# A change to a kernel

A Trainium2 kernel in raw Bass. Each change is traced through the code before it is run; then its result is given, and at the end why.

## The inputs

The reference program's inputs, by name, type and shape:

~~~text
L0_attn_x: float32 [16, 256, 128]
L0_attn_context: float32 [2, 256, 96]
L0_attn_Wq: float32 [128, 1024]
L0_attn_Wk: float32 [96, 1024]
L0_attn_Wv: float32 [96, 1024]
L0_attn_Wout: float32 [1024, 128]
L0_attn_bout: float32 [128]
L0_ffn_gate_w: float32 [8, 128]
L0_ffn_gate_b: float32 [8]
L0_ffn_expert_bias: float32 [8]
L0_ffn_w1: float32 [8, 128, 512]
L0_ffn_b1: float32 [8, 512]
L0_ffn_w2: float32 [8, 512, 128]
L0_ffn_b2: float32 [8, 128]
~~~

## The kernel

This version passes the check below. Parts that the changes do not touch are left out, as marked.

~~~python
import concourse.bass as bass
from concourse import mybir
from contextlib import ExitStack
P = 128
EPS = 1e-05
def macaron_kernel(nc, x, context, Wq, Wk, Wv, Wout, bout, gate_w, gate_b, expert_bias, w1, b1, w2, b2, out):
    fp32, f32r, i32, bf16, fp16 = (mybir.dt.float32, mybir.dt.float32r, mybir.dt.int32, mybir.dt.bfloat16,
                                   mybir.dt.float16)
    ALU = mybir.AluOpType
    ACT = mybir.ActivationFunctionType
    AX = mybir.AxisListType
    ds = bass.ds
    N = x.shape[0] * x.shape[1]
    D = x.shape[2]
    T = N // P
# ... lines 16 to 18 left out
    H = Wq.shape[1] // D
    SCALE = float(D) ** -0.5
    SHARPEN = 1.5
    E, F = w1.shape[0], w1.shape[2]
    FC = F // P
    SLOTS = T + E - 1
    G = 4
    NG = T // G
    CH = 8
    NCH = T // CH
    HALF = T // 2
    ROW = D + 3
    SHIFT, RSTD, ID = D, D + 1, D + 2
    R = 12
# ... lines 33 to 37 left out
    REGION = T + 1
# ... lines 39 to 42 left out
    with ctx:
        def sb(name, shape, dt, where=ctx):
            return where.enter_context(nc.sbuf_tensor(name, shape, dt))
        def sem(name):
            return ctx.enter_context(nc.semaphore(name))
        ROWS = sb("rows", [P, T, ROW], fp32)
# ... lines 49 to 56 left out
        XNT = sb("xnT_or_oT", [P, G * P], fp32)
        XS = sb("slot_rows", [P, R, ROW], fp32)
        IDN = sb("ident", [P, P], fp32)
        BEFORE = sb("before", [P, P], bf16)
        ONES = sb("ones", [P, P], bf16)
        FILL = sb("fill", [P, ROW], fp32)
        NHALF = sb("nhalf", [P, CH], fp32)
        GWT = sb("gate_wT", [P, E], fp32)
# ... lines 65 to 67 left out
        TIDX = sb("tile_index", [P, SLOTS], fp32)
# ... lines 69 to 73 left out
        LG = sb("logits", [P, G, E], fp32)
        MX = sb("row_max", [P, G], fp32)
        OH = [sb(f"onehot{k}", [P, E, 1 + G], bf16) for k in range(2)]
        BASE = sb("region_base", [P, E, G], bf16)
        BASER = sb("region_row", [P, E], fp32)
# ... lines 79 to 82 left out
        CNTI = sb("counts_int", [P, 2, E], i32)
        TAIL = sb("region_tail", [P, E], i32)
        ET = sb("expert_of_tile", [P, SLOTS], i32)
        TB = sb("block_of_tile", [P, SLOTS], i32)
# ... lines 87 to 92 stand in the diff
        SU = sb("row_sum", [P, 4], fp32)
        RI = sb("row_inv", [P, 4], fp32)
        with ExitStack() as prep:
            WQR = sb("wq", [P, H, D], fp32, prep)
            WKR = sb("wk", [C, H, D], fp32, prep)
            WVR = sb("wv", [C, H, D], fp32, prep)
# ... lines 99 to 110 left out
            OHA = sb("onehot_first", [P, T, E], bf16, prep)
# ... lines 112 to 124 left out
            ISF = sb("row_of_slot_f", [P, 3, SLOTS], fp32, prep)
            WRAW = sb("w_raw", [P, E, F], fp32, prep)
        with ExitStack() as ffn:
            B1 = sb("b1", [P, E, F], fp32, ffn)
            B2 = sb("b2", [P, E, D], fp32, ffn)
# ... lines 130 to 146 left out
        BK = [ctx.enter_context(nc.psum_tensor(f"bank{i}", [P, 512], fp32)) for i in range(8)]
# ... lines 148 to 158 left out
        m_ps, vw_ps = sem("m_ps"), sem("vw_ps")
# ... lines 160 to 175 left out
        x2_T, x2T_kept, x2_logits = sem("x2_T"), sem("x2T_kept"), sem("x2_logits")
        onehot_step, onehot_ready, sum_ready = sem("onehot_step"), sem("onehot_ready"), sem("sum_ready")
        rank_ps, ranked, pos_step, pos_ready = sem("rank_ps"), sem("ranked"), sem("pos_step"), sem("pos_ready")
        sorted_rows = [sem(f"sorted_rows{k}") for k in range(2)]
        total_ps = sem("total_ps")
        table_step = [sem(f"table_step{r}") for r in range(2)]
        routed = sem("routed")
        tail_ready, tail_filled = sem("tail_ready"), sem("tail_filled")
        b1_in = sem("b1_in")
        b2_in = sem("b2_in")
# ... lines 186 to 189 left out
        s_xn, s_xT, s_xhi, s_xlo, s_h, s_hb, s_hT, s_hhi, s_hlo, s_y, s_yhi, s_ylo, s_fin, s_xb = (
# ... lines 191 to 196 left out
        scores, neg_max, probs, row_inv, normed = (sem("scores"), sem("neg_max_ready"), sem("probs_ready"),
                                                   sem("row_inv_ready"), sem("probs_normed"))
        pT_ps, pT_hi, pT_lo, av = sem("probsT_ps"), sem("probsT_hi_ready"), sem("probsT_lo_ready"), sem("av_done")
        o_kept, oT_ps, x2_ready = sem("o_kept"), sem("oT_ps"), sem("x2_ready")
        block = ctx.enter_context(nc.Block())
        HG = H * G
        UNITS = NG * HG
        LAG_T, LAG_AV = 3, 8
        XT_BANK, LOGIT_BANK, WT_BANK, WW_BANK = [0, 1], [2, 3], 4, 5
        M_BANK = [6, 6, 6, 1, 6, 1, 6, 1]
# ... lines 207 to 212 stand in the diff
        def unit(u):
            return 0 <= u < UNITS
        def after(n, s, back):
            g = n // HG - back
            return [g] if n % HG == s and 0 <= g < NG else []
        def ahead(n, s):
            return after(n, s, -1)
        def tiles(step, lags):
            for m in range(SLOTS + lags):
                step(m)
# ... lines 223 to 228 left out
        def live(m, lag):
            return 0 <= m - lag < SLOTS
# ... lines 231 to 240 left out
        def fill_tails(eng, experts_):
            eng.wait_ge(tail_ready, 1)
            for e in experts_:
                row = register_of(eng, TAIL[0:1, e:e + 1], E * REGION * P - P)
                eng.dma_start(slots[ds(row, P), :], FILL[:, :]).then_inc(tail_filled, 16)
# ... lines 246 to 250 left out
        def _(sp):
            def load_x(c):
                sp.dma_start(ROWS[:, CH * c:CH * c + CH, 0:D], x_rows[:, CH * c:CH * c + CH, :]).then_inc(x_in[c], 16)
            def load_w1(e):
                sp.dma_start(WRAW[:, e, :], w1[e]).then_inc(w_in[e], 16)
            def load_w2(e):
# ... lines 257 to 267 stand in the diff
                if "q" in names:
                    sp.dma_start(WQR[:, hs, :], Wq.rearrange("d (h q) -> d h q", h=H)[:, hs, :]).then_inc(attw_in[k], 16)
                    sp.dma_start(WOR[:, hs, :], Wout.rearrange("(h p) q -> p h q", h=H)[:, hs, :])\
                        .then_inc(attw_in[k], 16)
                if "k" in names:
                    sp.dma_start(WKR[:, hs, :], Wk.rearrange("c (h q) -> c h q", h=H)[:, hs, :])\
# ... lines 274 to 283 left out
            for c in range(NCH):
                sp.wait_ge(x_shift, c + 1)
                sp.dma_start(xs_rows[:, CH * c:CH * c + CH, :], ROWS[:, CH * c:CH * c + CH, :]).then_inc(xs_out, 16)
            for e in range(E):
# ... lines 288 to 294 stand in the diff
            sp.wait_ge(xs_out, 16 * NCH)
            sp.wait_ge(packed_ready, 1)
            def load_group(g):
                sp.dma_start(ROWS[:, G * g:G * g + G, :],
# ... lines 299 to 302 left out
            for j in range(SLOTS):
                row = register_of(sp, DOFF[0:1, j:j + 1], N)
                wait_rows(sp, 0, j)
                if j:
                    sp.wait_ge(x1_out, 16 * j)
                sp.dma_start(x1[ds(row, P), :], XS[:, j % R, :]).then_inc(x1_out, 16)
                for g in range(NG):
                    if last_tile(g) == j - 1:
                        load_group(g)
            sp.wait_ge(x1_out, 16 * SLOTS)
# ... lines 313 to 336 stand in the diff
        def _(pool):
            pool.memset(ONES[:, :], 1.0).then_inc(consts_ready, 1)
            pool.memset(IDN[:, :], 0.0).then_inc(memsets, 1)
            pool.memset(NHALF[:, :], -0.5).then_inc(memsets, 1)
            pool.wait_ge(memsets, 1)
            pool.affine_select(out=IDN[:, :], in_=IDN[:, :], compare_op=ALU.not_equal, fill=1.0, base=0,
                               pattern=[[-1, P]], channel_multiplier=1).then_inc(consts_ready, 1)
# ... lines 344 to 349 stand in the diff
            pool.wait_ge(memsets, 4)
            pool.affine_select(out=BEFORE[:, :], in_=BEFORE[:, :], compare_op=ALU.is_ge, fill=1.0, base=0,
# ... lines 352 to 367 left out
            for c in range(NCH):
                own = slice(CH * c, CH * c + CH)
# ... lines 370 to 410 left out
            def x2_power(g):
                own = slice(G * g, G * g + G)
                pool.wait_ge(x2_ve, g + 1)
                apart(pool, pool_passed)
                pool.tensor_tensor(ROWS[:, own, RSTD], ROWS[:, own, RSTD], NHALF[:, 0:G], ALU.pow)\
                    .then_inc(x2_rstd, 1)
            def sort_tile(g, i):
                if i == 0:
                    pool.wait_ge(pos_ready, g + 1)
                    pool.wait_ge(x2_shift, g + 1)
                    apart(pool, pool_passed)
                pool.indirect_dma_start(slots, bass.IndirectOffsetOnAxis(ap=POS[g % 2][:, i:i + 1], axis=0),
                                        ROWS[:, G * g + i, :], None).then_inc(sorted_rows[g % 2], 16)
            def slot(n):
                if n and unit(n - 1):
# ... lines 426 to 428 left out
                    pool.tensor_scalar(PR[:, u % 4, :], PR[:, u % 4, :], RI[:, u % 4:u % 4 + 1], 1.0,
                                       ALU.mult, ALU.mult).then_inc(normed, 1)
                for g in ahead(n, 12):
                    ln_power(g)
                for i in range(G):
                    for g in after(n, 6 + 2 * i, 2):
                        sort_tile(g, i)
                for g in after(n, 28, 1):
                    x2_power(g)
# ... lines 438 to 446 stand in the diff
                    add_low(1, j)
                    wait_rows(pool, 1, j)
                    apart(pool, pool_passed)
# ... lines 450 to 455 stand in the diff
            act.dma_start(GWR[:, :], gate_w).then_inc(small_in, 16)
            act.dma_start(GB[:, :], gate_b.partition_broadcast(P)).then_inc(small_in, 16)
            act.dma_start(EB[:, :], expert_bias.partition_broadcast(P)).then_inc(small_in, 16)
            act.dma_start(CTX[:, :, :], context.rearrange("b m c -> (b m) c").rearrange("(k p) c -> p k c", p=P))\
                .then_inc(ctx_in, 16)
            first = slice(0, H // 2)
            act.dma_start(WKR[:, first, :], Wk.rearrange("c (h q) -> c h q", h=H)[:, first, :]).then_inc(attw_in[0], 16)
            act.dma_start(WVR[:, first, :], Wv.rearrange("c (h q) -> c h q", h=H)[:, first, :]).then_inc(attw_in[0], 16)
            act.dma_start(BO[:, :], bout.rearrange("(d a) -> d a", a=1)).then_inc(bout_in, 16)
            def xT_keep(q):
# ... lines 466 to 468 left out
                act.activation(XTC[q % 2], BK[XT_BANK[q % 2]][:, :], ACT.Copy).then_inc(xT_kept, 1)
# ... lines 470 to 538 left out
            def experts(r):
# ... lines 540 to 546 left out
                def step(m):
# ... lines 548 to 562 left out
                    if live(m, 0):
                        act.wait_ge(s_xT, SLOTS * r + m + 1)
                        if m >= 2:
                            act.wait_ge(s_h, SLOTS * r + m - 1)
# ... lines 567 to 580 stand in the diff
                if unit(n):
                    act.wait_ge(neg_max, n + 1)
                    if n >= 4:
                        act.wait_ge(pT_ps, n - 3)
                    act.activation(PR[:, n % 4, :], BK[n % 2][:, :], ACT.Exp, bias=NM[:, n % 4:n % 4 + 1],
                                   accum_out=SU[:, n % 4:n % 4 + 1]).then_inc(probs, 1)
                if unit(n - LAG_T):
                    u = n - LAG_T
                    act.wait_ge(pT_ps, u + 1)
                    if u == 0:
                        wait_rows(act, 0, SLOTS - 1)
                    if u % G == 0 and u // G >= 2:
                        act.wait_ge(av, G * (u // G) - G)
                    act.activation(PTH[:, (u // G) % 2, :, (u % G) * P:(u % G + 1) * P],
                                   BK[2 + u % 2][:, :].rearrange("p (c q) -> p c q", c=KC), ACT.Copy)\
                        .then_inc(pT_hi, 1)
# ... lines 597 to 605 left out
            def o_evac(g):
                if g == 0:
                    act.wait_ge(bout_in, 16)
                act.wait_ge(av, HG * (g + 1))
                if g:
                    act.wait_ge(x2_logits, g)
                act.activation(XNT[:, :], BK[4 + g % 2][:, :], ACT.Identity, bias=BO[:, 0:1]).then_inc(o_kept, 1)
# ... lines 613 to 622 stand in the diff
            v = nc.vector
            def x_stats(c):
# ... lines 625 to 630 left out
            def x_moments(c):
# ... lines 632 to 636 left out
                own = ROWS[:, CH * c:CH * c + CH, RSTD]
# ... lines 638 to 652 left out
            def pick_rows(hf):
                own = slice(HALF * hf, HALF * hf + HALF)
                wide = lambda b: b[:, :].unsqueeze(1).to_broadcast([P, HALF, E])
                over = lambda b: b.unsqueeze(2).to_broadcast([P, HALF, E])
                lg, chosen = LG0[:, :, :], OHA[:, own, :]
# ... lines 658 to 678 left out
            def split_ranks(hf):
                own = slice(HALF * hf, HALF * hf + HALF)
                done = 5 * hf
                dve.wait_ge(rank0_ps, hf + 1)
                counted = BK[LOGIT_BANK[hf]][:, RANKS0:RANKS0 + E * HALF].rearrange("p (t e) -> p t e", e=E)
# ... lines 684 to 691 left out
                v.tensor_copy(LOF[:, own], RNI[:, 1, :]).then_inc(rank0_step, 1)
# ... lines 693 to 699 left out
            def link(ins, step, count):
                count[0] += 1
# ... lines 702 to 731 stand in the diff
                     step, count)
                link(v.tensor_reduce(SIDX[:, :], SWT[:, :, :], AX.X, ALU.add), step, count)
                link(v.scalar_tensor_tensor(out=SIDX[:, :], in0=HIF[:, :], scalar=1.0 / P, in1=SIDX[:, :],
                                            op0=ALU.mult, op1=ALU.add), step, count)
# ... lines 736 to 743 left out
            def rows_of_slots():
                dve.wait_ge(place_ps, NCH)
                code = BK[PLACE_BANK][:, 0:SLOTS]
                empty, below, row = (ISF[:, i, :] for i in range(3))
                v.tensor_scalar(empty, code, 0.0, float(N), ALU.is_equal, ALU.mult).then_inc(place_step, 1)
                v.tensor_scalar(below, code, 0.0, float(N // 2 - 1), ALU.is_lt, ALU.add).then_inc(place_step, 1)
                dve.wait_ge(place_step, 3)
                v.tensor_tensor(row, code, below, ALU.add).then_inc(place_step, 1)
                dve.wait_ge(place_step, 4)
                v.tensor_tensor(ISLOT[:, :], row, empty, ALU.add).then_inc(islot_ready, 1)
            def packed_rows():
                step, count = table_step[0], table_count[0]
                link(v.tensor_scalar(spare, tiles_of, float(P), None, ALU.mult), step, count)
                link(v.tensor_tensor(spare, spare, total0, ALU.subtract), step, count)
                link(v.tensor_tensor(SEL[:, :, :], SEL[:, :, :], per_tile(spare), ALU.mult), step, count)
                dve.wait_ge(routed, 1)
                link(v.tensor_reduce(ETF[:, :], SEL[:, :, :], AX.X, ALU.add), step, count)
# ... lines 761 to 776 stand in the diff
                                W2HL[:, e, :, 0, :].bitcast(fp32), ALU.subtract).then_inc(w2_lo, 1)
            def head(h):
                dve.wait_ge(m_hi, h + 1)
                v.tensor_tensor(ML[:, h, :], BK[M_BANK[h]][:, :], MH[:, h, :].bitcast(fp32), ALU.subtract)\
# ... lines 781 to 789 left out
            v.tensor_copy(GWT[:, :], BK[VW_BANK[0]][:, 0:E]).then_inc(gate_ready, 1)
# ... lines 791 to 814 left out
            v.scalar_tensor_tensor(out=VAL[:, :], in0=VAL[:, :], scalar=0.0, in1=VAL[:, :], op0=ALU.is_ge,
                                   op1=ALU.add).then_inc(place_step, 1)
# ... lines 817 to 823 left out
            head(5)
            slot_onehots(2)
# ... lines 826 to 832 stand in the diff
            w2_low(1)
            def ln_stats(job, tiles_):
                for i in tiles_:
                    last = v.bn_stats(BN[0][:, i, :], ROWS[:, G * job + i, 0:D])
                if i == G - 1:
                    last.then_inc(ln_bn, 1)
            def ln_moments(job):
# ... lines 840 to 846 left out
                v.tensor_scalar(VE[:, :], MV[:, :, 1], EPS, None, ALU.add).then_inc(ln_ve, 1)
# ... lines 848 to 863 left out
            def experts(r):
                def step(m):
                    if m == 2:
                        dve.wait_ge(b2_in, 16 * (r + 1))
# ... lines 868 to 873 stand in the diff
                        dve.wait_ge(s_h, SLOTS * r + j + 1)
                        if j >= 3:
                            dve.wait_ge(s_hT, SLOTS * r + j - 2)
                        v.tensor_tensor(HB[:, j % 3, :].unsqueeze(1), BK[2 + j % 2][:, :].unsqueeze(1),
                                        B1[:, ds(e, 1), :], ALU.add).then_inc(s_hb, 1)
                        row = XS[:, j % R, 0:D].unsqueeze(1)
                        v.tensor_tensor(row, row, B2[:, ds(e, 1), :], ALU.add).then_inc(s_xb, 1)
                    if live(m, 5):
                        j = m - 5
                        row = XS[:, j % R, 0:D]
                        dve.wait_ge(s_ylo, SLOTS * r + j + 1)
                        dve.wait_ge(s_xb, SLOTS * r + j + 1)
                        v.scalar_tensor_tensor(out=row, in0=BK[6 + j % 2][:, 0:D], scalar=0.5, in1=row,
                                               op0=ALU.mult, op1=ALU.add).then_inc(s_yhi, 1)
                        if j >= CLOSE:
                            dve.wait_ge(s_yhi, SLOTS * r + j + 1)
                            v.tensor_tensor(row, row, YT[:, j % 2, :], ALU.add).then_inc(s_close, 1)
                    if live(m, 3):
                        j = m - 3
                        dve.wait_ge(s_hhi, SLOTS * r + j + 1)
                        v.scalar_tensor_tensor(out=HTL[:, j % 2, :], in0=BK[4 + j % 2][:, :], scalar=0.0,
                                               in1=HTH[:, j % 2, :].bitcast(fp32), op0=ALU.max,
                                               op1=ALU.subtract).then_inc(s_hlo, 1)
                    if live(m, 0):
                        dve.wait_ge(s_xhi, SLOTS * r + m + 1)
                        v.tensor_tensor(XTL[:, m % 2, :], BK[m % 2][:, 0:P], XTH[:, m % 2, :].bitcast(fp32),
                                        ALU.subtract).then_inc(s_xlo, 1)
# ... lines 901 to 906 stand in the diff
                        ln_moments(0)
                    if r == 0 and m == SLOTS + 1:
# ... lines 909 to 920 stand in the diff
                if i == G - 1:
                    last.then_inc(x2_bn, 1)
            def x2_moments(g):
                dve.wait_ge(x2_bn, g + 1)
                for i in range(G):
                    last = v.bn_aggr(ROWS[:, G * g + i, SHIFT:SHIFT + 2], BN[1][:, i, :])
                last.then_inc(x2_agg, 1)
                dve.wait_ge(x2_agg, g + 1)
                own = ROWS[:, G * g:G * g + G, RSTD]
                v.tensor_scalar(own, own, EPS, None, ALU.add).then_inc(x2_ve, 1)
            def x2_shift_of(g):
                dve.wait_ge(x2_rstd, g + 1)
                shift_of(slice(G * g, G * g + G)).then_inc(x2_shift, 1)
            CHAIN = 6
            def onehot(g, steps):
                bias = lambda b: b[:, :].unsqueeze(1).to_broadcast([P, G, E])
                over = lambda b: b.unsqueeze(2).to_broadcast([P, G, E])
                lg = LG[:, :, :]
                k = g % 2
                mine = OH[k]
                for i in steps:
                    if i == 0:
                        dve.wait_ge(x2_logits, g + 1)
                        dve.wait_ge(x2_rstd, g + 1)
# ... lines 945 to 951 stand in the diff
                    elif i == 2:
                        v.tensor_reduce(MX[:, :], lg, AX.X, ALU.max).then_inc(onehot_step, 1)
                    elif i == 3:
                        v.tensor_tensor(lg, lg, over(MX[:, :]), ALU.is_ge).then_inc(onehot_step, 1)
                    elif i == 4:
                        v.tensor_tensor(lg, lg, bias(PREF), ALU.mult).then_inc(onehot_step, 1)
                    elif i == 5:
                        v.tensor_reduce(MX[:, :], lg, AX.X, ALU.max).then_inc(onehot_step, 1)
                    elif i == 6:
                        v.tensor_tensor(mine[:, :, 1:1 + G].rearrange("p e t -> p t e"), lg, over(MX[:, :]),
                                        ALU.is_equal).then_inc(onehot_ready, 1)
                    elif i == 7:
                        dve.wait_ge(onehot_ready, g + 1)
                        with nc.allow_low_precision(reason="whole numbers up to T are exact"):
                            v.tensor_reduce(OH[1 - k][:, :, 0], mine[:, :, :], AX.X, ALU.add)\
                                .then_inc(sum_ready, 1)
            def positions(g, steps):
                k = g % 2
# ... lines 970 to 976 stand in the diff
                        v.tensor_reduce(POSF[:, :], WRK[:, :, :].rearrange("p e t -> p t e"), AX.X, ALU.add)\
                            .then_inc(pos_step, 1)
                    else:
                        dve.wait_ge(pos_step, g + 1)
                        if g >= 2:
                            dve.wait_ge(sorted_rows[k], 16 * G * (g // 2))
                        v.tensor_copy(POS[k][:, :], POSF[:, :]).then_inc(pos_ready, 1)
            def slot(n):
                if unit(n):
                    dve.wait_ge(scores, n + 1)
                    v.tensor_reduce(NM[:, n % 4:n % 4 + 1], BK[n % 2][:, :], AX.X, ALU.max, negate=True)\
                        .then_inc(neg_max, 1)
                if unit(n - LAG_T - 1):
                    u = n - LAG_T - 1
                    dve.wait_ge(pT_hi, u + 1)
# ... lines 992 to 1015 left out
                for g in after(n, 27, 1):
                    x2_moments(g)
                for g in after(n, 30, 1):
                    x2_shift_of(g)
                for i in range(3):
                    for g in after(n, 29 + i, 1):
# ... lines 1022 to 1037 stand in the diff
            def x_transposes(q):
                pe.wait_ge(x_in[q // 2], 16)
# ... lines 1040 to 1047 left out
            def x_gate(q):
                pe.wait_ge(xT_kept, q + 1)
                out_ = BK[LOGIT_BANK[q // G]]
# ... lines 1051 to 1057 left out
            def ranks0(hf):
                pe.wait_ge(picked, hf + 1)
                out_ = BK[LOGIT_BANK[hf]][:, RANKS0:RANKS0 + E * HALF].rearrange("p (t e) -> p t e", e=E)
                own = OHA[:, HALF * hf:HALF * hf + HALF, :]
# ... lines 1062 to 1086 left out
            def three(out_, wh, wl, mh, ml, start, stop):
                pe.matmul(out_, wh, mh, start=start, stop=False)
                pe.matmul(out_, wh, ml, start=False, stop=False)
                return pe.matmul(out_, wl, mh, start=False, stop=stop)
            def xn_transposes(job, bank):
                pe.wait_ge(ln_xn, job + 1)
                for i in range(G):
                    last = pe.transpose(BK[bank][:, i * P:(i + 1) * P], XN[:, i, :], IDN[:, :])
# ... lines 1095 to 1100 stand in the diff
                        j = m - 3
                        pe.wait_ge(s_hb, SLOTS * r + j + 1)
                        for c in range(FC):
                            last = pe.transpose(BK[4 + j % 2][:, c * P:(c + 1) * P], HB[:, j % 3, c * P:(c + 1) * P],
                                                IDN[:, :])
# ... lines 1106 to 1108 left out
                    if live(m, 4):
# ... lines 1110 to 1114 left out
                        for c in range(FC):
                            pe.matmul(BK[6 + j % 2][:, 0:2 * D].rearrange("p (a s d) -> p a s d", a=1, s=2),
                                      HTH[:, j % 2, c * P:(c + 1) * P], W2HL[:, ds(e, 1), c, :, :],
                                      start=(c == 0), stop=False)
# ... lines 1119 to 1124 stand in the diff
                    if live(m, 1):
                        j = m - 1
                        pe.wait_ge(s_xlo, SLOTS * r + j + 1)
                        three(BK[2 + j % 2][:, :].unsqueeze(1), XTH[:, j % 2, :], XTL[:, j % 2, :],
                              W1H[:, ds(e1, 1), :], W1L[:, ds(e1, 1), :], True, True).then_inc(s_h, 1)
                    if r == 0 and m == SLOTS + 2:
# ... lines 1131 to 1136 stand in the diff
            pe.wait_ge(consts_ready, 2)
            x_transposes(0)
            x_transposes(1)
            pe.wait_ge(gw_step, 4)
            pe.transpose(BK[VW_BANK[0]][:, 0:E], GWR[:, :], IDN[0:E, 0:E]).then_inc(gate_ps, 1)
# ... lines 1142 to 1148 left out
            def head_transposes(h):
                if h % (H // 2) == 0:
                    pe.wait_ge(attw_in[2 * h // H], 16 * 4)
# ... lines 1152 to 1212 left out
            def slot(n):
# ... lines 1214 to 1233 left out
                if unit(n - LAG_T):
                    u = n - LAG_T
                    pe.wait_ge(normed, u + 1)
                    if u >= 2:
                        pe.wait_ge(pT_lo, u - 1)
# ... lines 1239 to 1241 left out
                    last.then_inc(pT_ps, 1)
# ... lines 1243 to 1245 left out
                for g in after(n, 14, 1):
                    o_transposes(g)
                for g in after(n, 20, 1):
                    x2_transposes(g)
                for g in after(n, 24, 1):
# ... lines 1251 to 1272 stand in the diff
                pe.wait_ge(onehot_ready, g + 1)
# ... lines 1274 to 1280 stand in the diff
                    pe.matmul(out_[:, :, i:G], ONES[:, :], mine[:, :, i:i + 1].to_broadcast([P, E, G - i]),
                              start=False, stop=False)
                pe.matmul(out_, BEFORE[:, :], mine[:, :, 1:1 + G], start=False, stop=True).then_inc(rank_ps, 1)
            def totals1():
# ... lines 1285 to 1297 stand in the diff
        "L0_ffn_gate_w", "L0_ffn_gate_b", "L0_ffn_expert_bias", "L0_ffn_w1", "L0_ffn_b1", "L0_ffn_w2", "L0_ffn_b2"]
def kernel(**inputs):
# ... lines 1300 to 1314 left out
~~~

## The check

Each version is built for the chip and then run in the instruction-level simulator with its race detector on. The run must end, and the outputs must be finite and agree with the reference within bounds. A version can fail by a data race, a semaphore race, a deadlock, NaN or inf, wrong values, a read of memory that it has not written, or a refusal by the build. The simulator fills memory that was never written with NaN and refuses most reads of bytes that still belong to an earlier tile. The race detector takes semaphore waits and drains, with what follows from them, as order. Queue order serves between TensorE's matmuls and transposes, except in the row-tile case below; on another engine it does not order a compute instruction's write after an earlier compute instruction's read, whatever the distance. It also counts as data races, when nothing orders them, two engines on one PSUM bank and 32-partition quadrant, reads included; two matmuls from different row tiles of one tiling mode into one bank and quadrant; and two Pool instructions in which different Q7 cores both read or both write the same 16 partitions, the cores being counted from each operand's start partition. A wait on an engine's compute instruction covers its earlier compute instructions. Most reads of SBUF or PSUM bytes last written under another tensor's name are refused, padding included.

## Change 1, to the kernel above

~~~diff
--- before.py
+++ after.py
@@ -87,6 +87,8 @@
         ISLOT = sb("row_of_slot", [P, SLOTS], i32)
         DOFF = sb("packed_row_of_tile", [P, SLOTS], i32)
         ETF = sb("tile_f", [P, SLOTS], fp32)
+        CUT = sb("early_ends", [P, 1 + E], fp32)
+        DONE = sb("early_blocks", [P, E + 1], fp32)
         SEL = sb("sel", [P, SLOTS, E], fp32)
         ONF = sb("ones_f", [P, 1], fp32)
         NM = sb("neg_max", [P, 4], fp32)
@@ -207,6 +209,13 @@
         VW_BANK = [7, 7, 7, 0, 7, 0, 7, 0]
         LOGITS, RANKS0, RANKS, TOTALS = 0, P, 0, 64
         TOTAL_BANK, PLACE_BANK, RANK_BANK = 2, 3, 7
+        EARLY_GROUP = NG - 3
+        EARLY = (EARLY_GROUP + 1) * G - (E - 1)
+        LATE = SLOTS - EARLY
+        ROW_STEP, STAT_STEP, LOGIT_STEP, RANK_STEP = 1, 2, 4, 6
+        EARLY_LINKS = 13
+        def router_bank(g, step=0):
+            return (step - 1) % 2 if g == NG - 1 else RANK_BANK
         def rounds(slot):
             for n in range(UNITS + LAG_AV):
                 slot(n)
@@ -257,11 +266,10 @@
                 sp.wait_ge(w1_lo, e + 1)
                 sp.dma_start(WRAW[:, e, :].rearrange("p (c d) -> p c d", c=FC),
                              w2[e].rearrange("(c p) d -> p c d", p=P)).then_inc(w_in[e], 16)
-            def load_biases(r):
+            def load_biases():
                 sp.dma_start(B1[:, :, :], b1.partition_broadcast(P)).then_inc(b1_in, 16)
-                if r == 0:
-                    sp.wait_ge(m_ps, H)
-                    sp.wait_ge(vw_ps, H)
+                sp.wait_ge(m_ps, H)
+                sp.wait_ge(vw_ps, H)
                 sp.dma_start(B2[:, :, :], b2.partition_broadcast(P)).then_inc(b2_in, 16)
             def load_heads(k, names):
                 hs = slice(H // 2 * k, H // 2 * (k + 1))
@@ -288,7 +296,7 @@
                 load_w2(e)
             sp.wait_ge(wT_ps, H)
             sp.wait_ge(ww_ps, H)
-            load_biases(0)
+            load_biases()
             sp.wait_ge(fill_ready, 1)
             sp.dma_start(slots[E * REGION * P:, :].rearrange("(j p) w -> p j w", p=P),
                          FILL[:, :].unsqueeze(1).to_broadcast([P, EMPTY, ROW])).then_inc(tail_filled, 16)
@@ -313,24 +321,31 @@
             for g in range(NG):
                 if last_tile(g) == SLOTS - 1:
                     load_group(g)
-            sp.wait_ge(pT_hi, UNITS)
-            sp.wait_ge(pT_lo, UNITS)
-            sp.wait_ge(av, UNITS)
-            load_biases(1)
-            fill_tails(sp, range(0, E, 2))
-            sp.wait_ge(routed, 2)
-            sp.wait_ge(tail_filled, 16 * (E + 1))
-            for k in range(2):
-                sp.wait_ge(sorted_rows[k], 16 * T // 2)
             def load(m):
-                if not live(m, 0):
-                    return
                 block_ = register_of(sp, TB[0:1, m:m + 1], E * REGION + EMPTY - 1)
                 if m >= R:
                     sp.wait_ge(pool_moved[m % R], 16 * (users(m % R) + m // R))
                 sp.dma_start(XS[:, m % R:m % R + 1, :], slot_tiles[:, ds(block_, 1), :])\
                     .then_inc(slot_in[m % R], 16)
-            tiles(load, 0)
+            sp.wait_ge(routed, 2)
+            for k in range(2):
+                sp.wait_ge(sorted_rows[k], 16 * G * (EARLY_GROUP + 1) // 2)
+            for m in range(R):
+                load(m)
+            sp.wait_ge(scores, UNITS)
+            sp.wait_ge(pT_ps, UNITS)
+            sp.dma_start(B1[:, :, :], b1.partition_broadcast(P)).then_inc(b1_in, 16)
+            sp.wait_ge(av, UNITS - G)
+            sp.dma_start(B2[:, :, :], b2.partition_broadcast(P)).then_inc(b2_in, 16)
+            fill_tails(sp, range(E))
+            for m in range(R, EARLY):
+                load(m)
+            sp.wait_ge(routed, 3)
+            sp.wait_ge(tail_filled, 16 * (E + 1))
+            for k in range(2):
+                sp.wait_ge(sorted_rows[k], 16 * T // 2)
+            for m in range(EARLY, SLOTS):
+                load(m)
             for k in range(R):
                 sp.wait_ge(pool_moved[k], 16 * 2 * users(k))
         @block.gpsimd
@@ -344,6 +359,8 @@
             pool.memset(BEFORE[:, :], 0.0).then_inc(memsets, 1)
             pool.memset(FILL[:, :], 0.0).then_inc(memsets, 1)
             pool.memset(ONF[:, :], 1.0)
+            pool.memset(CUT[:, 0:1], 0.0)
+            pool.memset(DONE[:, E:E + 1], 0.0)
             pool.memset(OH[0][:, :, 0:1], 0.0)
             pool.memset(XS[:, R - 1, :], 0.0)
             pool.iota(ROWS[:, :, ID].bitcast(i32), pattern=[[1, T]], base=0, channel_multiplier=T)
@@ -438,9 +455,6 @@
             rounds(slot)
             for i in range(1, G):
                 sort_tile(NG - 2, i)
-            x2_power(NG - 1)
-            for i in range(G):
-                sort_tile(NG - 1, i)
             def step(m):
                 if live(m, 5):
                     j = m - 5
@@ -450,6 +464,11 @@
                     pool.indirect_dma_start(
                         out_rows, bass.IndirectOffsetOnAxis(ap=XS[:, j % R, ID:ID + 1].bitcast(i32), axis=0),
                         XS[:, j % R, 0:D], None, bounds_check=N - 1, oob_is_err=False).then_inc(pool_moved[j % R], 16)
+                if m == STAT_STEP:
+                    x2_power(NG - 1)
+                if RANK_STEP < m <= RANK_STEP + G // 2:
+                    for i in range(2):
+                        sort_tile(NG - 1, 2 * (m - RANK_STEP - 1) + i)
             tiles(step, 5)
         @block.scalar
         def _(act):
@@ -567,14 +586,18 @@
                         act.activation(XTH[:, m % 2, :], BK[m % 2][:, 0:P], ACT.Copy).then_inc(s_xhi, 1)
                     if live(m, -1):
                         slot_norm(m + 1)
+                    if r == 1 and m == STAT_STEP:
+                        x2T_evac(NG - 1)
                     if r == 0 and m == SLOTS + 1:
                         ln_norm(0, range(G // 2, G))
                     if r == 0 and m == SLOTS + 3:
                         act.wait_ge(s_hb, SLOTS)
                         ln_keep(0, 1)
                 if r == 1:
-                    fill_tails(act, range(1, E, 2))
+                    act.wait_ge(av, UNITS - G)
                 slot_norm(0)
+                if r == 1:
+                    o_evac(NG - 1)
                 tiles(step, 5)
             experts(0)
             def slot(n):
@@ -613,10 +636,8 @@
             def x2T_evac(g):
                 act.wait_ge(x2_T, g + 1)
                 act.wait_ge(oT_ps, g + 1)
-                act.activation(XNT[:, :], BK[7][:, :], ACT.Copy).then_inc(x2T_kept, 1)
+                act.activation(XNT[:, :], BK[router_bank(g, STAT_STEP)][:, :], ACT.Copy).then_inc(x2T_kept, 1)
             rounds(slot)
-            o_evac(NG - 1)
-            x2T_evac(NG - 1)
             experts(1)
         @block.vector
         def _(dve):
@@ -702,30 +723,33 @@
                 ins.then_inc(step, 1)
                 dve.wait_ge(step, count[0])
             tiles_of, ends, starts, spare = (CNT[:, i, :] for i in range(4))
-            per_tile = lambda a: a.unsqueeze(1).to_broadcast([P, SLOTS, E])
+            per_tile = lambda a, n=SLOTS: a.unsqueeze(1).to_broadcast([P, n, E])
             table_count = [[0], [0]]
-            def count_tiles(r, total):
+            def count_tiles(r, total, first, i):
                 step, count = table_step[r], table_count[r]
-                link(v.tensor_scalar(CNTI[:, 0, :], total, float(P - 1), None, ALU.add), step, count)
-                link(v.tensor_scalar(CNTI[:, 1, :], CNTI[:, 0, :], 7, None, ALU.arith_shift_right), step, count)
-                link(v.tensor_copy(tiles_of, CNTI[:, 1, :]), step, count)
+                if i == 0:
+                    link(v.tensor_scalar(CNTI[:, 0, :], total, float(first), None, ALU.add), step, count)
+                elif i == 1:
+                    link(v.tensor_scalar(CNTI[:, 1, :], CNTI[:, 0, :], 7, None, ALU.arith_shift_right), step, count)
+                else:
+                    link(v.tensor_copy(tiles_of, CNTI[:, 1, :]), step, count)
+            def ends_of(r):
                 link(v.tensor_tensor_scan(ends, ONF[:, 0:1].to_broadcast([P, E]), tiles_of, 0.0, ALU.mult, ALU.add),
-                     step, count)
-            def experts_of_tiles(r):
-                step, count = table_step[r], table_count[r]
+                     table_step[r], table_count[r])
+            def experts_of_tiles():
+                step, count = table_step[0], table_count[0]
                 link(v.tensor_tensor(SEL[:, :, :], per_tile(ends), TIDX[:, :].unsqueeze(2).to_broadcast([P, SLOTS, E]),
                                      ALU.is_le), step, count)
                 link(v.tensor_reduce(ETF[:, :], SEL[:, :, :], AX.X, ALU.add), step, count)
-                ins = v.tensor_scalar(ET[:, :], ETF[:, :], float(E - 1), None, ALU.min)
-                if r == 0:
-                    ins.then_inc(routed, 1)
-                else:
-                    link(ins, step, count)
+                v.tensor_scalar(ET[:, :], ETF[:, :], float(E - 1), None, ALU.min).then_inc(routed, 1)
             total0 = BK[TOTAL_BANK][:, 0:E]
-            total1 = BK[RANK_BANK][:, TOTALS:TOTALS + E]
+            total_early = BK[RANK_BANK][:, TOTALS:TOTALS + E]
+            total1 = BK[router_bank(NG - 1, RANK_STEP)][:, TOTALS:TOTALS + E]
             def places():
                 dve.wait_ge(total_ps, 1)
-                count_tiles(0, total0)
+                for i in range(3):
+                    count_tiles(0, total0, P - 1, i)
+                ends_of(0)
                 step, count = table_step[0], table_count[0]
                 link(v.tensor_tensor(starts, ends, tiles_of, ALU.subtract), step, count)
                 link(v.tensor_tensor(SWT[:, :, :], OHA[:, :, :], starts.unsqueeze(1).to_broadcast([P, T, E]), ALU.mult),
@@ -761,16 +785,59 @@
                 link(v.scalar_tensor_tensor(out=ETF[:, :], in0=TIDX[:, :], scalar=float(P), in1=ETF[:, :],
                                             op0=ALU.mult, op1=ALU.subtract), step, count)
                 v.tensor_scalar(DOFF[:, :], ETF[:, :], float(N), None, ALU.min).then_inc(packed_ready, 1)
-            def blocks_of_tiles():
-                dve.wait_ge(total_ps, 2)
-                v.tensor_tensor(TAIL[:, :], total1, BASER[:, :], ALU.add).then_inc(tail_ready, 1)
-                count_tiles(1, total1)
+            def blocks(first, n, i, after_):
                 step, count = table_step[1], table_count[1]
-                link(v.tensor_scalar(spare, tiles_of, -1.0, float(REGION), ALU.mult, ALU.add), step, count)
-                experts_of_tiles(1)
-                link(v.tensor_tensor(SEL[:, :, :], SEL[:, :, :], per_tile(spare), ALU.mult), step, count)
-                link(v.tensor_reduce(ETF[:, :], SEL[:, :, :], AX.X, ALU.add), step, count)
-                v.tensor_tensor(TB[:, :], ETF[:, :], TIDX[:, :], ALU.add).then_inc(routed, 1)
+                own = slice(first, first + n)
+                sel = SEL[:, 0:n, :]
+                if i == 0:
+                    link(v.tensor_tensor(sel, per_tile(ends, n), TIDX[:, 0:n].unsqueeze(2).to_broadcast([P, n, E]),
+                                         ALU.is_le), step, count)
+                elif i == 1:
+                    link(v.tensor_reduce(ETF[:, 0:n], sel, AX.X, ALU.add), step, count)
+                elif i == 2:
+                    link(v.tensor_scalar(ET[:, own], ETF[:, 0:n], float(E - 1), None, ALU.min), step, count)
+                elif i == 3:
+                    link(v.tensor_tensor(sel, sel, per_tile(spare, n), ALU.mult), step, count)
+                elif i == 4:
+                    link(v.tensor_reduce(ETF[:, 0:n], sel, AX.X, ALU.add), step, count)
+                else:
+                    v.scalar_tensor_tensor(out=TB[:, own], in0=ETF[:, 0:n], scalar=after_, in1=TIDX[:, 0:n],
+                                           op0=ALU.add, op1=ALU.add).then_inc(routed, 1)
+            def early_table(i):
+                step, count = table_step[1], table_count[1]
+                if i == 0:
+                    dve.wait_ge(total_ps, 2)
+                if i < 3:
+                    count_tiles(1, total_early, 0, i)
+                elif i == 3:
+                    ends_of(1)
+                elif i == 4:
+                    link(v.tensor_scalar(spare, tiles_of, -1.0, float(REGION), ALU.mult, ALU.add), step, count)
+                elif i < 11:
+                    blocks(0, EARLY, i - 5, CUT[:, 0:1])
+                elif i == 11:
+                    link(v.tensor_scalar(CUT[:, 1:1 + E], ends, float(EARLY), None, ALU.min), step, count)
+                elif i == 12:
+                    link(v.tensor_tensor(DONE[:, 0:E], CUT[:, 1:1 + E], CUT[:, 0:E], ALU.subtract), step, count)
+                else:
+                    link(v.tensor_tensor(starts, DONE[:, 1:1 + E], DONE[:, 0:E], ALU.subtract), step, count)
+            def late_table(i):
+                step, count = table_step[1], table_count[1]
+                if i == 0:
+                    dve.wait_ge(total_ps, 3)
+                    v.tensor_tensor(TAIL[:, :], total1, BASER[:, :], ALU.add).then_inc(tail_ready, 1)
+                if i < 3:
+                    count_tiles(1, total1, P - 1, i)
+                elif i == 3:
+                    link(v.tensor_tensor(tiles_of, tiles_of, DONE[:, 0:E], ALU.subtract), step, count)
+                elif i == 4:
+                    ends_of(1)
+                elif i == 5:
+                    link(v.tensor_scalar(spare, tiles_of, -1.0, float(REGION), ALU.mult, ALU.add), step, count)
+                elif i == 6:
+                    link(v.tensor_tensor(spare, spare, starts, ALU.add), step, count)
+                else:
+                    blocks(EARLY, LATE, i - 7, DONE[:, 0:1])
             def w2_low(e):
                 dve.wait_ge(w2_hi, e + 1)
                 v.tensor_tensor(W2HL[:, e, :, 1, :], WRAW[:, e, :].rearrange("p (c d) -> p c d", c=FC),
@@ -826,7 +893,7 @@
             slot_onehots(3)
             head(6)
             rows_of_slots()
-            experts_of_tiles(0)
+            experts_of_tiles()
             head(7)
             packed_rows()
             w2_low(0)
@@ -868,6 +935,8 @@
                         v.tensor_scalar(B2[:, :, :], B2[:, :, :], 0.5, None, ALU.mult).then_inc(bias_half, 1)
                         dve.wait_ge(bias_half, r + 1)
                         dve.wait_ge(b1_in, 16 * (r + 1))
+                    if r == 1 and m == EARLY + 2:
+                        dve.wait_ge(routed, 3)
                     if live(m, 2):
                         j = m - 2
                         e = expert(dve, j)
@@ -901,6 +970,8 @@
                     if r == 0 and m < 3:
                         w2_low(2 * m + 2)
                         w2_low(2 * m + 3)
+                    if r == 1:
+                        last_group(m)
                     if r == 0 and m == SLOTS - 2:
                         dve.wait_ge(x1_in[0], 16)
                         ln_stats(0, range(G))
@@ -909,12 +980,34 @@
                         ln_shift_of(0)
                         ln_first()
                 tiles(step, 5)
+            def last_group(m):
+                g = NG - 1
+                if m == ROW_STEP:
+                    for i in range(G):
+                        new_row(g, i)
+                if m == STAT_STEP:
+                    for i in range(G):
+                        x2_stats(g, i)
+                    x2_moments(g)
+                if m == LOGIT_STEP - 1:
+                    x2_shift_of(g)
+                if m == LOGIT_STEP:
+                    onehot(g, range(5))
+                if m == LOGIT_STEP + 1:
+                    onehot(g, range(5, 8))
+                if m == RANK_STEP:
+                    positions(g, range(3))
+                    late_table(0)
+                for k in range(4):
+                    if m == RANK_STEP + 1 + k:
+                        for i in range(1 + 3 * k, 4 + 3 * k):
+                            late_table(i)
             experts(0)
             xT_low(0, 1, slice(0, G * P))
             def new_row(g, i):
                 dve.wait_ge(oT_ps, g + 1)
                 row = ROWS[:, G * g + i, 0:D]
-                v.tensor_tensor(row, row, BK[7][:, i * D:(i + 1) * D], ALU.add).then_inc(x2_ready, 1)
+                v.tensor_tensor(row, row, BK[router_bank(g, ROW_STEP)][:, i * D:(i + 1) * D], ALU.add).then_inc(x2_ready, 1)
             def x2_stats(g, i):
                 dve.wait_ge(x2_ready, G * g + i + 1)
                 last = v.bn_stats(BN[1][:, i, :], ROWS[:, G * g + i, 0:D])
@@ -945,7 +1038,7 @@
                     elif i < 7:
                         dve.wait_ge(onehot_step, CHAIN * g + i)
                     if i == 0:
-                        v.tensor_tensor(lg, BK[7][:, 0:G * E].rearrange("p (t e) -> p t e", e=E),
+                        v.tensor_tensor(lg, BK[router_bank(g, LOGIT_STEP)][:, 0:G * E].rearrange("p (t e) -> p t e", e=E),
                                         over(ROWS[:, G * g:G * g + G, RSTD]), ALU.mult).then_inc(onehot_step, 1)
                     elif i == 1:
                         v.tensor_tensor(lg, lg, bias(GBEB), ALU.add).then_inc(onehot_step, 1)
@@ -970,7 +1063,7 @@
                 for i in steps:
                     if i == 0:
                         dve.wait_ge(rank_ps, g + 1)
-                        counted = BK[RANK_BANK][:, RANKS:RANKS + E * G].rearrange("p (e t) -> p e t", e=E)
+                        counted = BK[router_bank(g, RANK_STEP)][:, RANKS:RANKS + E * G]                            .rearrange("p (e t) -> p e t", e=E)
                         v.tensor_tensor(WRK[:, :, :], counted, OH[k][:, :, 1:1 + G], ALU.mult).then_inc(ranked, 1)
                     elif i == 1:
                         dve.wait_ge(ranked, g + 1)
@@ -1022,16 +1115,12 @@
                         onehot(g, range(3 * i, min(3 * i + 3, 8)))
                     for g in after(n, 3 + i, 2):
                         positions(g, [i])
+                for i in range(14):
+                    for g in after(n, 6 + i, 2):
+                        if g == EARLY_GROUP:
+                            early_table(i)
             rounds(slot)
-            for i in range(G):
-                new_row(NG - 1, i)
-            for i in range(G):
-                x2_stats(NG - 1, i)
-            x2_moments(NG - 1)
-            x2_shift_of(NG - 1)
-            onehot(NG - 1, range(8))
-            positions(NG - 1, range(3))
-            blocks_of_tiles()
+            dve.wait_ge(routed, 2)
             experts(1)
         @block.tensor
         def _(pe):
@@ -1095,6 +1184,10 @@
                 last.then_inc(ln_T, 1)
             def experts(r):
                 def step(m):
+                    if r == 1 and m == 5:
+                        pe.wait_ge(ranked, NG - 1)
+                    if r == 1 and m == EARLY + 1:
+                        pe.wait_ge(routed, 3)
                     if live(m, 1):
                         e1 = expert(pe, m - 1)
                     if live(m, 3):
@@ -1119,6 +1212,8 @@
                             last = pe.matmul(BK[6 + j % 2][:, 0:D].unsqueeze(1), HTL[:, j % 2, c * P:(c + 1) * P],
                                              W2HL[:, ds(e, 1), c, 0, :], start=False, stop=(c == FC - 1))
                         last.then_inc(s_y, 1)
+                    if r == 1:
+                        last_group(m)
                     if live(m, 0):
                         pe.wait_ge(s_xn, SLOTS * r + m + 1)
                         pe.transpose(BK[m % 2][:, 0:P], XSN[:, m % 2, :], IDN[:, :]).then_inc(s_xT, 1)
@@ -1131,6 +1226,29 @@
                         pe.wait_ge(xn_first, 1)
                         xn_transposes(0, 1)
                 tiles(step, 4)
+            def last_group(m):
+                g = NG - 1
+                if m == ROW_STEP + 1:
+                    pe.wait_ge(x2_ready, G * NG)
+                if m == STAT_STEP + 1:
+                    pe.wait_ge(x2T_kept, NG)
+                if m == LOGIT_STEP + 1:
+                    pe.wait_ge(onehot_step, 6 * g + 1)
+                if m == RANK_STEP + 1:
+                    pe.wait_ge(ranked, NG)
+                    pe.wait_ge(tail_ready, 1)
+                    pe.wait_ge(table_step[1], EARLY_LINKS + 1)
+                if m in (ROW_STEP, STAT_STEP, LOGIT_STEP, RANK_STEP):
+                    pe.wait_ge(s_xlo, SLOTS + m)
+                if m == ROW_STEP:
+                    o_transposes(g)
+                if m == STAT_STEP:
+                    x2_transposes(g)
+                if m == LOGIT_STEP:
+                    x2_gate(g)
+                if m == RANK_STEP:
+                    ranks(g)
+                    totals1()
             pe.wait_ge(consts_ready, 1)
             for _ in range(14):
                 keep_clock()
@@ -1251,22 +1369,30 @@
                     x2_gate(g)
                 for g in after(n, 1, 2):
                     ranks(g)
+                for g in after(n, 5, 2):
+                    if g == EARLY_GROUP:
+                        pe.wait_ge(sum_ready, g + 1)
+                        pe.matmul(BK[RANK_BANK][:, TOTALS:TOTALS + E], ONES[:, :], OH[1 - g % 2][:, :, 0],
+                                  start=True, stop=True).then_inc(total_ps, 1)
             def o_transposes(g):
                 pe.wait_ge(o_kept, g + 1)
                 if g:
                     pe.wait_ge(ranked, g)
+                if g == NG - 2:
+                    pe.wait_ge(table_step[1], 1)
                 for i in range(G):
-                    last = pe.transpose(BK[7][:, i * D:(i + 1) * D], XNT[:, i * P:(i + 1) * P], IDN[:, :])
+                    last = pe.transpose(BK[router_bank(g, ROW_STEP)][:, i * D:(i + 1) * D], XNT[:, i * P:(i + 1) * P], IDN[:, :])
                 last.then_inc(oT_ps, 1)
             def x2_transposes(g):
                 pe.wait_ge(x2_ready, G * g + G)
                 for i in range(G):
-                    last = pe.transpose(BK[7][:, i * P:(i + 1) * P], ROWS[:, G * g + i, 0:D], IDN[:, :])
+                    last = pe.transpose(BK[router_bank(g, STAT_STEP)][:, i * P:(i + 1) * P], ROWS[:, G * g + i, 0:D],
+                                        IDN[:, :])
                 last.then_inc(x2_T, 1)
             def x2_gate(g):
                 pe.wait_ge(x2T_kept, g + 1)
                 for i in range(G):
-                    last = pe.matmul(BK[7][:, i * E:(i + 1) * E], XNT[:, i * P:(i + 1) * P], GWT[:, :],
+                    last = pe.matmul(BK[router_bank(g, LOGIT_STEP)][:, i * E:(i + 1) * E], XNT[:, i * P:(i + 1) * P], GWT[:, :],
                                      start=True, stop=True)
                 last.then_inc(x2_logits, 1)
             def ranks(g):
@@ -1274,7 +1400,7 @@
                 if g:
                     pe.wait_ge(sum_ready, g)
                     pe.wait_ge(ranked, g)
-                out_ = BK[RANK_BANK][:, RANKS:RANKS + E * G].rearrange("p (e t) -> p e t", e=E)
+                out_ = BK[router_bank(g, RANK_STEP)][:, RANKS:RANKS + E * G].rearrange("p (e t) -> p e t", e=E)
                 mine = OH[g % 2]
                 pe.matmul(out_, ONES[:, :], BASE[:, :, :], start=True, stop=False)
                 for i in range(G):
@@ -1285,13 +1411,8 @@
                 pe.wait_ge(sum_ready, NG)
                 pe.wait_ge(ranked, NG)
                 pe.matmul(total_out, ONES[:, :], OH[0][:, :, 0], start=True, stop=True).then_inc(total_ps, 1)
-            total_out = BK[RANK_BANK][:, TOTALS:TOTALS + E]
+            total_out = BK[router_bank(NG - 1, RANK_STEP)][:, TOTALS:TOTALS + E]
             rounds(slot)
-            o_transposes(NG - 1)
-            x2_transposes(NG - 1)
-            x2_gate(NG - 1)
-            ranks(NG - 1)
-            totals1()
             pe.wait_ge(routed, 2)
             experts(1)
 _INS = ["L0_attn_x", "L0_attn_context", "L0_attn_Wq", "L0_attn_Wk", "L0_attn_Wv", "L0_attn_Wout", "L0_attn_bout",
~~~

### Trace

**Step 1. The diff in order.**
- New SBUF tensors CUT and DONE.
- New constants EARLY_GROUP, EARLY, LATE, the *_STEP numbers, EARLY_LINKS, and `router_bank` (banks 0 and 1 for the last group, else 7).
- SP: `load_biases` loses its round argument. Round 1 loads are split into R early ones, the B1/B2 reloads, `fill_tails` for all experts, loads up to EARLY, then the late ones.
- Pool: two memsets. The last group's `x2_power` and `sort_tile` move into steps 2, 7 and 8.
- ACT: `fill_tails` is removed, `wait_ge(av, UNITS - G)` added. `o_evac` and `x2T_evac` of the last group move into `experts(1)`.
- DVE: the tables are split into `early_table` (slots) and `late_table` (steps 6 to 10). `last_group(m)` is added in `step`.
- PE: an early total is added in bank 7. `last_group(m)` is added in `step`, and the tail after `rounds(slot)` goes.

**Step 2. Sizes.** M_BANK has 8 entries, so H is 8. `w2_low` is called for 0 to 7, so E is 8. LOGITS before RANKS0 = 128 fits HALF * E with HALF = 16, so T = 32, NG = 8, SLOTS = 39, UNITS = 256, EARLY_GROUP = 5, EARLY = 17, LATE = 22. These are inferred from printed lines. The steps below that matter do not depend on exact values.

**Step 3. Are 17 full blocks certain after groups 0 to 5?** They hold 24 * 128 = 3072 rows. Eight experts can leave at most 8 * 127 = 1016 over, so at least 2056 rows lie in full blocks, which is 17 blocks. `first` = 0 gives the floor. The constant is right.

**Step 4. Link counts and routed values.** `early_table` has links at 0–2, 3, 4, 5–9, 11, 12 and 13, which is 13 = EARLY_LINKS. Step 10 increments `routed` to 2. `late_table(0)` makes link 14, which PE's `table_step[1], EARLY_LINKS + 1` expects. `late_table` ends at i = 12 in step 10 with `routed` = 3. PE asks for 3 at m = 18 (tile 17), DVE at m = 19 (tile 17). These agree.

**Step 5. Late block arithmetic.** `spare` = REGION - tiles + DONE[e+1] - DONE[e]. Summed below expert e this gives e * REGION - start + DONE[e] - DONE[0], and `after_` adds DONE[0]. With every expert passed, DONE[E] = 0 leaves the empty blocks. CUT[:, 0:1] and DONE[:, E:E+1] are written by Pool memsets before any table reads them, and later Pool increments cover them. Values hold.

**Step 6. Early total in bank 7: does PE overwrite ranks that DVE still reads?** The matmul is at n = 229 and its own wait is `sum_ready`. `positions(5, [0])` reads the bank in DVE slot 227. At n = 229 PE has passed `wait_ge(pT_lo, u - 1)` with u = 226, so 225 increments. The printed lines hide the incrementing line; if it is DVE's work for unit 224, it stands in slot 228, after that read. The overwrite by `o_transposes(6)` waits for `table_step[1]` of 1, after the total is read.

**Step 7. Sorted-row counts.** SP waits for 192 on each semaphore. Group 6's POS write waits for 192 on k = 0, and group 7's on k = 1, so no later increment can fill an early count.

**Step 8. B1 and B2 reloads.** Their new waits are `scores`, `pT_ps` and `av` of 252. Which attention buffers share their bytes is in left-out lines, so nothing is concluded.

**Step 9. Bank sharing in the last group.** PE in step m runs `last_group(m)` and only then, for tile m,
`pe.transpose(BK[m % 2][:, 0:P], XSN[:, m % 2, :], IDN[:, :]).then_inc(s_xT, 1)`.
- m = 1: bank 0, after `s_xlo` ≥ 40 (tile 0 read). At m = 2 the `x2_ready` of 32 frees it before tile 2.
- m = 2: bank 1, after `s_xlo` ≥ 41. At m = 3 `x2T_kept` of 8 frees it.
- m = 4: bank 1, after 43. At m = 5 `onehot_step` ≥ 43 frees it.
- m = 6: bank 1, after 45. At m = 7 `ranked`, `tail_ready` and `table_step` free it.

The bank handovers themselves are ordered.

**Step 10. Can each engine advance through steps 1 to 5?** DVE's step m has `if live(m, 0): dve.wait_ge(s_xhi, SLOTS * r + m + 1)` before its own `last_group(m)`. So anything DVE does in `last_group(m)` needs tile m's transpose from PE, which follows PE's `last_group(m)`. PE must therefore not wait in `last_group(m)` for DVE's `last_group(m)`.
- m = 1: PE waits `o_kept` from ACT, `ranked` 7 and `s_xlo` 40. `ranked` 7 comes from `positions(6, [0])` at n = 259. Fine.
- m = 2: `x2_ready` 32 comes from DVE step 1. Fine.
- m = 3: `x2T_kept` 8 comes from ACT step 2. Fine.
- m = 4: `x2_gate` needs the same. Fine.
- m = 5: `onehot_step` 43 comes from DVE step 4. Also `ranked` 7. Fine.

**Step 11. Step 6.** PE runs `ranks(g)` and `totals1()`. `ranks(7)` needs `onehot_ready` 8 (DVE step 5), `sum_ready` 7 and `ranked` 7. It completes and increments `rank_ps` to 8. `totals1` then has `pe.wait_ge(sum_ready, NG)`, met in DVE step 5, and `pe.wait_ge(ranked, NG)`, which is `ranked` ≥ 8.

Who gives the eighth increment? Only `positions(g, ...)` with i = 0, once per group. In `slot`, `after(n, 3 + i, 2)` with n up to 263 reaches g = 6 at most. Group 7's call is `positions(g, range(3))` in DVE's `last_group` at m == RANK_STEP, that is step 6.

**Step 12. Can DVE get there first?** DVE in step 6 first waits `s_xhi` ≥ 39 + 7 = 46. ACT gives that after `act.wait_ge(s_xT, SLOTS * r + m + 1)` = 46. PE has transposed tiles 0 to 5 of the round, so `s_xT` is 45. The 46th is tile 6's transpose, which PE issues after `last_group(6)` returns. PE stands at `ranked` ≥ 8, and its wait holds its queue. The Trainium skill, on the big picture, says that each engine has its own instruction stream and that they meet only through semaphores; in PE's stream the transpose stands behind this wait and cannot slip past it. In TensorE's queue only LDWEIGHTS is pulled ahead; MATMULs stay in program order.

The cycle is PE on DVE (`ranked`), DVE on ACT (`s_xhi`), ACT on PE (`s_xT`). In the removed tail, DVE ran `positions(NG - 1, range(3))` outside any tile step, so the same wait was met there.

**Step 13. Remaining places.** Pool at step 7 needs `pos_ready` 8, and SP's `fill_tails` needs `tail_ready`; both lie behind the same stop. Rows for tiles up to 7 are loaded early (R = 12), so SP is not an earlier stop. The new operands are legal: fp32 [P, 1] scalars, an SBUF int32 output, and one PSUM input per VectorE instruction.

**Step 14. Weighing.** The cycle at m = 6 does not depend on timing or data, as every schedule reaches it. The hidden aliasing of B1 and B2 is only a possibility. The forecast is that the run stops with PE, DVE and ACT waiting on each other.

Verdict before the run: it deadlocks (chance of passing: 3 in 100).

### Result

The version deadlocked.

~~~text
DeadlockException: Deadlock detected!
simulate(): machine quiescent with 12 timeline(s) still parked — deadlock:
  Core 0: ACT waits for PE, PE waits for DVE, DVE waits for ACT.
  Core 0: ACT is stuck at I-4597 (EventSemaphore, just before kernel.py:586): slot_xT_ps (Sem223) is 45 and must be >= 46. PE I-15698 (Matmult, kernel.py:1219) would add 1, but comes 1 instruction after I-15696, where PE is stuck; 32 more instructions would add to it.
  Core 0: PE is stuck at I-15696 (Matmult, kernel.py:1413): ranked (Sem183) is 7 and must be >= 8. DVE I-8483 (TensorTensor, kernel.py:1067) would add 1, but comes 1 instruction after I-8481, where DVE is stuck.
  Core 0: DVE is stuck at I-8481 (TensorTensor, kernel.py:968): slot_xT_hi_ready (Sem224) is 45 and must be >= 46. ACT I-4598 (Activation, kernel.py:586) would add 1, but comes 1 instruction after I-4597, where ACT is stuck; 32 more instructions would add to it.
  Core 0: SP is stuck at I-505 (TensorLoad, kernel.py:246): tail_ready (Sem192) is 0 and must be >= 1. DVE I-8490 (Tenso
~~~

## Trying a fix

Steps 11 and 12 found it: Sem183 `ranked` stays 7, Sem223 and Sem224 stay 45, SP's Sem192 line is cut. `totals1()` must follow tile 6's transpose yet keep its `ranked` wait for bank 1; step 6's end leaves every tile 6 producer already issued.

~~~diff
--- before.py
+++ after.py
@@ -1223,4 +1223,6 @@
                         three(BK[2 + j % 2][:, :].unsqueeze(1), XTH[:, j % 2, :], XTL[:, j % 2, :],
                               W1H[:, ds(e1, 1), :], W1L[:, ds(e1, 1), :], True, True).then_inc(s_h, 1)
+                    if r == 1 and m == RANK_STEP:
+                        totals1()
                     if r == 0 and m == SLOTS + 2:
                         pe.wait_ge(xn_first, 1)
@@ -1249,5 +1251,4 @@
                 if m == RANK_STEP:
                     ranks(g)
-                    totals1()
             pe.wait_ge(consts_ready, 1)
             for _ in range(14):
~~~

PE now issues tile 6's transpose before waiting for `ranked` of 8, so ACT and DVE reach `positions` and the total follows. Tile 6 uses bank 0; tile 7 still waits for both readers of the total in bank 1. `late_table(0)` needs nothing from step 7. The remaining risk is a fault hidden behind the stop, above all the reuse of attention buffers by B1, B2 and the slot buffers, whose layout is left out. Chance of passing: 80 in 100.

The patched version passed the check.

The run confirms the cure; the patched version was not run on a chip. It gives up `totals1()` ahead of tile 6's transpose and tile 5's first matmul. "every tile 6 producer already issued" is false: tile 6's matmul through `live(m, 1)` comes in step 7. "must follow" is too strong: ahead of `ranks(g)` the total would need no eighth `ranked`. The forecast names the buffer layout as left out.

## Why change 1 failed

The deciding rule is in the code: an engine must not wait, ahead of the instruction that lets another engine proceed, on that engine's later work. Before the change the same wait stood in a tail after `rounds(slot)`, where DVE ran `positions` outside any tile step.

A chip would hang too: the cycle consists of semaphore waits alone.

The trace in hindsight. The forecast before the first run was right. Step 12 decided it, with steps 10 and 11 supplying the DVE order and the single source of the eighth `ranked` increment.

Step 2 inferred the sizes. The message settles two of them: `ranked` ≥ 8 is NG, and 46 = SLOTS + 7 gives 39, with 32 further transposes for tiles 7 to 38. Step 13's remark that `fill_tails` lies behind the same stop is borne out by SP parked on `tail_ready`. Step 6 rested on an unprinted `pT_lo` increment, and step 8 left the B1 and B2 aliasing open; the patched version leaves those lines as they are, and the check found no fault in them.

To carry over. When work from a tail is moved into a pipelined tile loop, check for each wait it carries whether the engine that satisfies it must first receive, directly or through other engines, the result of a later instruction of this engine, in the same step or a later one. If so, place the wait after that instruction. If such a wait guards a shared PSUM bank, check that the bank is still free of the next tile at the new place, or whether issuing the guarded matmul earlier makes the wait unnecessary.
